# A change to a kernel

A Trainium2 kernel in raw Bass. Each change is traced through the code before it is run; then its result is given, and at the end why.

## The inputs

The reference program's inputs, by name, type and shape:

~~~text
x: float32 [6250, 256]
src: int32 [200000]
dst: int32 [200000]
edge_weight: float32 [200000]
L0_gnn_W: float32 [256, 256]
L0_mix_Wq: float32 [256, 256]
L0_mix_Wkv: float32 [512, 256]
L0_mix_Wproj: float32 [256, 256]
L0_mix_bproj: float32 [256]
L0_ffn_W_fx: float32 [256, 512]
L0_ffn_b_fx: float32 [512]
L0_ffn_W_x: float32 [256, 512]
L0_ffn_b_x: float32 [512]
L0_ffn_W_slice: float32 [64, 64]
L0_ffn_b_slice: float32 [64]
L0_ffn_W_q: float32 [64, 64]
L0_ffn_W_k: float32 [64, 64]
L0_ffn_W_v: float32 [64, 64]
L0_ffn_W_out: float32 [512, 256]
L0_ffn_b_out: float32 [256]
L0_ffn_temperature: float32 [1, 8, 1, 1]
L1_gnn_c1_w1: float32 [256, 256]
L1_gnn_c1_b1: float32 [256]
L1_gnn_c1_w2: float32 [256, 256]
L1_gnn_c1_b2: float32 [256]
L1_gnn_c1_g: float32 [256]
L1_gnn_c1_b: float32 [256]
L1_gnn_bn1_g: float32 [256]
L1_gnn_bn1_b: float32 [256]
L1_gnn_c2_w1: float32 [256, 256]
L1_gnn_c2_b1: float32 [256]
L1_gnn_c2_w2: float32 [256, 256]
L1_gnn_c2_b2: float32 [256]
L1_gnn_c2_g: float32 [256]
L1_gnn_c2_b: float32 [256]
L1_gnn_bn2_g: float32 [256]
L1_gnn_bn2_b: float32 [256]
L1_mix_wq: float32 [256, 256]
L1_mix_wk: float32 [256, 256]
L1_mix_wv: float32 [256, 256]
L1_mix_wo: float32 [256, 256]
L1_mix_bo: float32 [256]
L1_mix_ln_k_g: float32 [64]
L1_mix_ln_k_b: float32 [64]
L1_mix_ln_v_g: float32 [64]
L1_mix_ln_v_b: float32 [64]
L1_ffn_gamma: float32 [256]
L1_ffn_beta: float32 [256]
L1_ffn_Wr: float32 [256, 8]
L1_ffn_br: float32 [8]
L1_ffn_W1: float32 [8, 256, 512]
L1_ffn_b1: float32 [8, 512]
L1_ffn_W2: float32 [8, 512, 256]
L1_ffn_b2: float32 [8, 256]
~~~

## The kernel

This version passes the check below. Parts that the changes do not touch are left out, as marked.

~~~python
import concourse.bass as bass
from concourse import mybir
from contextlib import ExitStack, contextmanager
F32 = mybir.dt.float32
I32 = mybir.dt.int32
I16 = mybir.dt.int16
BF16 = mybir.dt.bfloat16
ALU = mybir.AluOpType
ACT = mybir.ActivationFunctionType
AX = mybir.AxisListType
P = 128
NODES = 6250
EDGES = 200000
C = 256
KC = C // P
# ... lines 16 to 18 left out
SUB = 8
TRIPS = -(-EDGES // (P * SUB * 4))
GROUPS = 4 * TRIPS
WINDOW = 64
# ... lines 23 to 25 left out
SUB_EDGES = 104
CHUNKS = 4 * SUPERS
# ... lines 28 to 33 left out
VIRTUAL = 4 * SLOTS
DENSE_FROM = HYBRID_TRIPS * 4 * P * SUB
EPS = 1e-5
HEADS0, HD0 = 8, 32
SLICES, SH = 64, 8
HEADS1, HD1 = 4, 64
# ... lines 40 to 46 left out
    def __init__(self, scalar, vector, tensor):
        self.scalar, self.vector, self.tensor = scalar, vector, tensor
# ... lines 49 to 57 left out
def pipelined(engine, head, tail, ahead=1, middle=None, late=None):
# ... lines 59 to 62 left out
    def step(t, u, i, then):
        head(t + ahead, then, i)
        if middle:
            middle(t, u, P)
        if late:
            late(t + ahead, then, i)
        tail(t, u, P)
# ... lines 70 to 114 left out
    def step(t, u):
        head_a(t + 1, 1 - u)
        tail_a(t, u)
        head_b(t + 1, 1 - u)
        tail_b(t, u)
# ... lines 120 to 141 left out
        def sem(name):
            sems.append(ctx.enter_context(nc.semaphore(name)))
            return sems[-1]
        sb = lambda name, shape, dt=F32: ctx.enter_context(nc.sbuf_tensor(name, shape, dt))
        pb = lambda name, shape=(P, 512), dt=F32: ctx.enter_context(nc.psum_tensor(name, list(shape), dt))
# ... lines 147 to 149 left out
            def _(pool):
                for s in sems:
                    pool.sem_clear(s)
# ... lines 153 to 158 left out
def setup_stage(nc, k):
    DC = CHUNKS * SUB
    E = SUB_EDGES
    with stage(nc) as (sb, pb, sem):
        dst = sb("dst", [P, GROUPS * SUB], I32)
        part = sb("part", [P, 2, GROUPS * SUB], I32)
# ... lines 165 to 331 left out
                def step(instruction):
                    instruction.then_inc(s_key, 1)
                    s[0] += 1
                    dve.wait_ge(s_key, s[0])
# ... lines 336 to 381 left out
        self.rows = sb(f"{name}_rows", [P, 2, SUB, C])
        self.hot = sb(f"{name}_hot", [P, 2, SUB, WINDOW])
        self.by_node = [sb(f"{name}_by_node{j}", [WINDOW, C]) for j in range(2)]
        self.total = [pb(f"{name}_total{j}") for j in range(2)]
# ... lines 386 to 461 left out
class Dense:
    def __init__(self, nc, k, name, weighted, s_added, sb, pb, sem):
        self.nc, self.k, self.weighted, self.s_added = nc, k, weighted, s_added
        E = SUB_EDGES
        spare = k.x[:, :, :].rearrange("p t c -> p (t c)")
        place = [0]
        def cut(n):
            place[0] += n
            return spare[:, place[0] - n:place[0]]
        self.block = cut(TILES * VIRTUAL).rearrange("p (t v) -> p t v", v=VIRTUAL)
        self.uses, self.before = ((0, 1, 0, 1), (-2, -1, 0, 1)) if weighted else ((0, 1, 2, 0), (-1, -3, -2, 0))
# ... lines 473 to 484 left out
        self.bank = [pb(f"{name}_bank{b}") for b in range(3)]
# ... lines 486 to 509 left out
    def make_hot(self, dve, s, c):
# ... lines 511 to 520 left out
        over = lambda buf: buf[:, mine].unsqueeze(1).to_broadcast([E, P, SUB])
# ... lines 522 to 558 left out
    def multiply(self, pe, s, first, last):
# ... lines 560 to 563 left out
        for t in range(first, last):
            product = self.nc.tensor.matmul(self.out[0:VIRTUAL, 0:C], self.block[:, t, :], self.k.rows[:, t, :], start=(t == 0), stop=(t == TILES - 1))
# ... lines 566 to 582 left out
class Late:
    def __init__(self, nc, k, name, g, d, sem):
        self.nc, self.k, self.name, self.g, self.d = nc, k, name, g, d
        spare = k.x[:, :, :].rearrange("p t c -> p (t c)")
        place = [0]
        def cut(n):
            place[0] += n
            return spare[:, place[0] - n:place[0]]
        n = 2 * CHUNKS * SUB
        self.left, self.low, self.weight = (cut(n) for f in range(3))
        self.block = cut(TILES * SLOTS).rearrange("p (t v) -> p t v", v=SLOTS)
# ... lines 594 to 597 left out
        self.s_load, self.s_v, self.s_p = (sem(f"{name}_late_{n}") for n in ("loaded", "vector", "tensor"))
# ... lines 599 to 627 left out
    def vector(self, dve, added):
        nc, k, d = self.nc, self.k, self.d
        def body(w, c, values):
# ... lines 631 to 633 left out
            nc.vector.tensor_tensor(self.low_hot, k.low_id[:, :, :], self.low[:, mine].unsqueeze(1).to_broadcast([P, P, SUB]), ALU.is_equal).then_inc(self.s_v, 1)
            dve.wait_ge(self.s_v, v + 1)
            if d.weighted:
                nc.vector.tensor_tensor(self.low_hot, self.low_hot, self.weight[:, mine].unsqueeze(1).to_broadcast([P, P, SUB]), ALU.mult).then_inc(self.s_v, 1)
# ... lines 638 to 642 left out
            dve.wait_ge(self.s_p, p)
# ... lines 644 to 646 left out
            dve.wait_ge(self.s_p, p + 1)
            nc.vector.tensor_copy(self.by_slot, d.out[0:SLOTS, 0:C]).then_inc(self.s_v, 1)
            dve.wait_ge(self.s_p, p + 2)
# ... lines 650 to 656 left out
    def tensor(self, pe):
        nc, k, d = self.nc, self.k, self.d
        def body(w, c, values):
            v, = values
            pe.wait_ge(self.s_v, v + 4)
            for b in range(3):
                last = fill_bank(nc, d.bank[b], b, self.code_hot, [self.low_hot])
            last.then_inc(self.s_p, 1)
# ... lines 665 to 667 left out
            last.then_inc(self.s_p, 1)
            pe.wait_ge(self.s_v, v + 6)
            carry(pe, k)
            for a in range(KC):
                last = nc.tensor.transpose(d.out[:, C + a * SLOTS:C + (a + 1) * SLOTS], self.by_slot[:, a * P:(a + 1) * P], k.ident[0:SLOTS, 0:SLOTS])
            last.then_inc(self.s_p, 1)
            pe.wait_ge(self.s_v, v + 7)
            carry(pe, k)
# ... lines 676 to 681 stand in the diff
    cuts = (0, 12, 24, 37, TILES)
# ... lines 683 to 691 left out
    with nc.Block() as block:
        @block.sync
        def _(sp):
            g.load_edges(sp, 0, 0)
            d.load_codes(sp, 0)
            work.load(sp, 0, 0, P)
# ... lines 698 to 711 left out
        def _(pool):
            g.gather(pool)
# ... lines 714 to 779 left out
        def _(pe):
# ... lines 781 to 785 left out
            def body(i, tiles, more):
# ... lines 787 to 799 left out
                of_tile(tiles, 1, work.tensor, pe, 0)
                d.multiply(pe, i, cuts[3], cuts[4])
                of_tile(tiles, 1, work.tensor, pe, 1)
# ... lines 803 to 811 left out
                of_tile(tiles, 1, work.tensor, pe, 2)
                if more:
                    d.build(pe, i + 1, 2)
                of_tile(tiles, 1, work.tensor, pe, 3)
                if more:
# ... lines 817 to 823 stand in the diff
    k.carried = ctx.enter_context(nc.semaphore("carried_waits"))
# ... lines 825 to 828 left out
    k.window_id = sb("window_id", [P, WINDOW])
# ... lines 830 to 832 left out
    k.ident = sb("ident", [P, P])
    k.ones = sb("ones", [P, P])
    k.half = sb("half", [P, 1])
    k.zero_b = sb("zero_b", [P, P], BF16)
    k.zero_wide = sb("zero_wide", [P, 512], BF16)
# ... lines 838 to 859 left out
    k.rows = wide[:, n:n + TILES * C].rearrange("p (t c) -> p t c", c=C)
# ... lines 861 to 865 left out
    def step(instruction):
        instruction.then_inc(s_step, 1)
        done[0] += 1
        dve.wait_ge(s_step, done[0])
# ... lines 870 to 877 left out
def row_scale(nc, pool, k, s_step, s_rstd):
    pool.wait_ge(s_step, MOMENTS)
    nc.gpsimd.tensor_tensor(k.rstd[:, :], k.moment[:, 0, :], k.half[:, 0:1].to_broadcast([P, TILES]), ALU.pow).then_inc(s_rstd, 1)
# ... lines 881 to 887 left out
            def _(dve):
                with dve.Fori(0, TILES) as t:
                    row_stats(nc, k, t).then_inc(s_stats, 1)
                dve.wait_ge(s_stats, TILES)
                row_moments(nc, dve, k, s_step)
            @block.gpsimd
            def _(pool):
                row_scale(nc, pool, k, s_step, s_rstd)
def keys_stage(nc, k):
    with stage(nc) as (sb, pb, sem):
# ... lines 898 to 908 left out
        kv = [pb(f"ky_kv{u}") for u in range(2)]
        context = pb("ky_context")
        keysum = pb("ky_keysum")
# ... lines 912 to 914 left out
        s_w, s_done, s_ctx, s_m = (sem(f"ky_{n}") for n in ("weights_loaded", "context_ready", "context_masked", "mix_ready"))
        s_xn, s_turned, s_xt, s_row, s_kv, s_neg, s_exp, s_val, s_key, s_sum = (sem(f"ky_{n}") for n in (
            "rows_ready", "rows_turned", "turned_copied", "table_row", "kv_ready", "negative_ready",
            "exp_ready", "value_copied", "key_ready", "context_added"))
        with nc.Block() as block:
# ... lines 920 to 978 left out
            def _(pe):
# ... lines 980 to 996 left out
                def products(t, u, rows):
# ... lines 998 to 1001 left out
                    for a in range(KC):
                        half = slice(a * P, (a + 1) * P)
                        last = nc.tensor.matmul(context[:, half], val[u][0:rows, half], key[u][0:rows, half], start=False, stop=stop,
                                                skip_group_check=True)
# ... lines 1006 to 1013 left out
class Attention0:
    def __init__(self, nc, k, sb, pb, sem):
        self.nc, self.k = nc, k
        spare = k.slices[:, :, :].rearrange("p q c -> p (q c)")
# ... lines 1018 to 1032 left out
        self.s_w = sem("at_weights_loaded")
# ... lines 1034 to 1043 left out
            def _(sp):
                sp.dma_start(self.wq, k.ins["L0_mix_WqT"].rearrange("(k p) n -> p k n", p=P)).then_inc(self.s_w, 16)
                sp.dma_start(self.bias, k.ins["L0_mix_bproj"].partition_broadcast(P)).then_inc(self.s_w, 16)
                sp.wait_ge(self.s_w, 32)
# ... lines 1048 to 1077 left out
    def vector(self, dve, step, t, u, rows):
        nc = self.nc
        by_head = lambda ap: ap.rearrange("p (h d) -> p h d", h=HEADS0)
        neg, exp, phi, prod, qn, den = self.neg, self.exp, self.phi, self.prod, self.qn, self.den
        if step == 1:
# ... lines 1083 to 1089 left out
            nc.vector.tensor_reduce(den[:, 0, :], by_head(prod[:, :]), AX.X, ALU.add).then_inc(self.s_den_sum, 1)
# ... lines 1091 to 1096 left out
            nc.vector.tensor_tensor(by_head(qn[:, :]), by_head(phi[:, :]), den[:, 2, :].unsqueeze(2).to_broadcast([P, HEADS0, HD0]), ALU.mult).then_inc(self.s_qn, 1)
# ... lines 1098 to 1103 left out
    def tensor(self, pe, step, t, u, rows):
# ... lines 1105 to 1117 left out
        if step == 2:
            pe.wait_ge(self.s_qn, t + 1)
            pe.wait_ge(self.s_qnt, t + 1)
            for a in range(KC):
                last = nc.tensor.transpose(self.q_turned[:, a * P:(a + 1) * P], self.qn[:, a * P:(a + 1) * P], k.ident[:, :])
            last.then_inc(self.s_qt, 1)
        if step == 3:
            pe.wait_ge(self.s_qnt, t + 2)
            pe.wait_ge(self.s_x, t + 1)
            for a in range(KC):
                last = nc.tensor.matmul(self.out, self.qn_t[:, a, :], k.mix0[:, a, :], start=(a == 0), stop=(a == KC - 1))
# ... lines 1129 to 1135 stand in the diff
        wg = sb("fu_wg", [P, KC, C])
        agg_t = [sb(f"fu_sums_t{u}", [P, KC, P]) for u in range(2)]
        out = [pb(f"fu_out{u}") for u in range(2)]
        s_w = sem("fu_weights_loaded")
# ... lines 1140 to 1144 left out
            def _(sp):
                sp.dma_start(wg[:, :, :], k.ins["L0_gnn_W"].rearrange("(k p) n -> p k n", p=P)).then_inc(s_w, 16)
                for r in range(TILES // PART):
                    sp.dma_start(k.x[:, r * PART:(r + 1) * PART, :],
                                 k.x_dram[r * PART * P:(r + 1) * PART * P, :].rearrange("(t p) c -> p t c", p=P)).then_inc(s_x_in[r], 16)
            @block.gpsimd
            def _(pool):
                row_scale(nc, pool, k, s_step, s_rstd)
# ... lines 1153 to 1173 left out
            def _(act):
                start_at_two(act, s_agg)
                def head(t, u, i):
                    free(act, s_out, t)
                    nc.scalar.activation(agg_t[u][:, :, :], nodes(k, t), ACT.Copy).then_inc(s_agg, 1)
                pipelined(act, head, no_tail)
# ... lines 1180 to 1203 left out
        s_w, s_clip, s_inv, s_wide, s_mat, s_b = (sem(f"sl_{n}") for n in ("loaded", "clipped", "inverted", "bias_wide", "products", "bias_summed"))
        with nc.Block() as block:
            @block.sync
            def _(sp):
                sp.dma_start(wx_t[:, :, :], k.ins["L0_ffn_W_xT"].rearrange("(q p) c -> p q c", p=P)).then_inc(s_w, 16)
                sp.dma_start(pair[:, :], k.ins["pair_slice"]).then_inc(s_w, 16)
                sp.dma_start(bx[:, :], k.ins["L0_ffn_b_x4"]).then_inc(s_w, 16)
                sp.dma_start(b_slice[:, :], k.ins["b_slice8"].partition_broadcast(P)).then_inc(s_w, 16)
                sp.dma_start(temp[:, :], k.ins["temperature"].partition_broadcast(P)).then_inc(s_w, 16)
# ... lines 1213 to 1241 left out
def slices_stage(nc, k, token, logits):
    with stage(nc) as (sb, pb, sem):
# ... lines 1244 to 1252 left out
        s_one, s_xn, s_turned, s_xt, s_lg, s_biased, s_top, s_off, s_exp, s_sum, s_inv, s_soft, s_kept, s_tok, s_xk = (sem(f"sw_{n}") for n in (
            "ones_set", "rows_ready", "rows_turned", "turned_copied", "logits_ready", "bias_added", "maximum_ready", "maximum_subtracted",
            "exp_ready", "exp_summed", "sum_inverted", "softmax_ready", "softmax_kept", "tokens_added", "rows_copied"))
        by_head = lambda ap: ap.rearrange("p (h g) -> p h g", h=SH)
# ... lines 1257 to 1259 left out
            def _(pool):
                start_at_two(pool, s_kept)
                def head(t, u, i):
                    pass
                def tail(t, u, rows):
                    ready(pool, s_soft, t)
                    nc.gpsimd.tensor_copy(at(k.soft, t), soft[u][:, :]).then_inc(s_kept, 1)
                pipelined(pool, head, tail)
# ... lines 1268 to 1341 left out
def slice_attention(nc, k, token, ps):
    with stage(nc) as (sb, pb, sem):
# ... lines 1344 to 1365 left out
        s_w, s_v, s_p, s_a = (sem(f"sa_{n}") for n in ("weights_loaded", "vector_steps", "tensor_steps", "exp_steps"))
        V, T = 20, 8
        with nc.Block() as block:
            @block.sync
            def _(sp):
                sp.dma_start(w_fx[:, :, :], k.ins["L0_ffn_W_fx"].rearrange("(k p) n -> p k n", p=P)).then_inc(s_w, 16)
                sp.dma_start(b_fx[:, :, :].rearrange("p q d -> p (q d)"), k.ins["L0_ffn_b_fx"].partition_broadcast(P)).then_inc(s_w, 16)
                sp.dma_start(pairs[:, :, :], k.ins["pair_qkv"].rearrange("i p d -> p i d")).then_inc(s_w, 16)
                sp.dma_start(w_out[:, :, :], k.ins["L0_ffn_W_out"].rearrange("(q p) c -> p q c", p=P)).then_inc(s_w, 16)
                sp.dma_start(mask[:, :], k.ins["blocks64"]).then_inc(s_w, 16)
# ... lines 1376 to 1384 left out
                    def step(instruction):
                        instruction.then_inc(s_v, 1)
                        done[0] += 1
                        dve.wait_ge(s_v, done[0])
# ... lines 1389 to 1422 left out
            def _(act):
                for q in range(4):
                    act.wait_ge(s_v, 2 + V * q + 14)
                    nc.scalar.activation(ex[:, :], sc[:, :], ACT.Exp).then_inc(s_a, 1)
            @block.tensor
            def _(pe):
                pe.wait_ge(s_w, 80)
                for q in range(4):
# ... lines 1431 to 1435 left out
                    last.then_inc(s_p, 1)
# ... lines 1437 to 1439 left out
                    last.then_inc(s_p, 1)
                    pe.wait_ge(s_v, base + 7)
                    nc.tensor.transpose(ps[0][:, 0:P], st[:, :], k.ident[:, :]).then_inc(s_p, 1)
# ... lines 1443 to 1445 left out
                    nc.tensor.matmul(ps[1][:, 2 * P:3 * P], st_t[:, :], pairs[:, 2, :], start=True, stop=True).then_inc(s_p, 1)
                    pe.wait_ge(s_v, base + 11)
                    nc.tensor.matmul(ps[0][:, 0:P], q_t[:, :], k_t[:, :], start=True, stop=True).then_inc(s_p, 1)
                    pe.wait_ge(s_v, base + 17)
                    nc.tensor.transpose(ps[1][:, 0:P], att[:, :], k.ident[:, :]).then_inc(s_p, 1)
                    pe.wait_ge(s_v, base + 18)
                    nc.tensor.matmul(ps[0][:, 0:P], v[:, :], att_t[:, :], start=True, stop=True).then_inc(s_p, 1)
                    pe.wait_ge(s_v, base + 19)
                    nc.tensor.matmul(ps[1][:, 0:C], o_t[:, :], w_out[:, q, :], start=True, stop=True).then_inc(s_p, 1)
def second_update_stage(nc, k):
    with stage(nc) as (sb, pb, sem):
# ... lines 1457 to 1461 left out
        s_w, s_zeros, s_kept = (sem(f"su_{n}") for n in ("bias_loaded", "zeros_stored", "x_stored"))
        s_soft, s_turned, s_copied, s_out, s_add, s_x, s_stats, s_step, s_rstd = (sem(f"su_{n}") for n in (
            "softmax_copied", "softmax_turned", "turned_copied", "out_ready", "out_added", "x_updated", "stats_ready", "moment_steps", "rstd"))
        with nc.Block() as block:
            @block.sync
            def _(sp):
                sp.dma_start(bias[:, :], k.ins["L0_ffn_b_out"].partition_broadcast(P)).then_inc(s_w, 16)
                sp.dma_start(k.expert_in.rearrange("(s p) c -> p s c", p=P),
                             k.zero_wide[:, :].bitcast(F32).unsqueeze(1).to_broadcast([P, SLOT_TILES, C])).then_inc(s_zeros, 16)
# ... lines 1471 to 1477 left out
            def _(pool):
                start_at_two(pool, s_soft)
                def head(t, u, i):
                    free(pool, s_turned, t)
                    nc.gpsimd.tensor_copy(soft[u][:, :], at(k.soft, t)).then_inc(s_soft, 1)
                pipelined(pool, head, no_tail)
                row_scale(nc, pool, k, s_step, s_rstd)
# ... lines 1485 to 1500 left out
            def _(act):
                start_at_two(act, s_copied)
                def head(t, u, i):
                    ready(act, s_turned, t)
                    free(act, s_out, t)
                    nc.scalar.activation(soft_t[u][:, :, :].rearrange("p k n -> p (k n)"), turned[u][:, :], ACT.Copy).then_inc(s_copied, 1)
                pipelined(act, head, no_tail)
            @block.tensor
            def _(pe):
                start_at_two(pe, s_turned, s_out)
                def head(t, u, i):
                    ready(pe, s_soft, t)
                    free(pe, s_copied, t)
                    for a in range(4):
                        last = nc.tensor.transpose(turned[u][:, a * P:(a + 1) * P], soft[u][:, a * P:(a + 1) * P], k.ident[:, :])
                    last.then_inc(s_turned, 1)
                def tail(t, u, rows):
# ... lines 1518 to 1520 left out
                        last = nc.tensor.matmul(out[u][:, 0:C], soft_t[u][:, q, :], k.slices[:, q, :], start=(q == 0), stop=(q == 3))
# ... lines 1522 to 1539 stand in the diff
            "scale_ready", "kv_ready", "product_added"))
        with nc.Block() as block:
            @block.sync
            def _(sp):
                sp.dma_start(self.w, k.ins["L1_mix_wkvT"].rearrange("(k p) n -> p k n", p=P)).then_inc(self.s_w, 16)
# ... lines 1545 to 1551 stand in the diff
    def load(self, sp, t, u, rows):
        if not isinstance(t, int) or t > 0:
            sp.wait_ge(self.s_turned, t)
        sp.dma_start(self.rows_in[u][:, :], tile_rows(self.k.normed, t)).then_inc(self.s_rows[u], 16)
    def scalar(self, act, step, t, u, rows):
# ... lines 1557 to 1560 left out
        if step == 1:
            act.wait_ge(self.s_eps, t + 1)
            nc.scalar.activation(self.rs[:, 1, :], self.rs[:, 0, :], ACT.Sqrt).then_inc(self.s_root, 1)
    def end_scalar(self, act):
# ... lines 1565 to 1572 stand in the diff
                last = nc.vector.bn_stats(bn[:, h, :], kv_ps[:, HD1 * h:HD1 * (h + 1)])
            last.then_inc(self.s_bn, 1)
            dve.wait_ge(self.s_bn, t + 1)
            carry(dve, self.k)
            for h in range(8):
                last = nc.vector.bn_aggr(mv[:, h, :], bn[:, h, :])
            last.then_inc(self.s_mv, 1)
# ... lines 1580 to 1592 stand in the diff
            pe.wait_ge(self.s_rows[u], 8 * (t - u) + 16)
            pe.wait_ge(self.s_mid, t + 1)
            for a in range(KC):
                last = nc.tensor.transpose(self.turned[:, a * P:(a + 1) * P], self.rows_in[u][:, a * P:(a + 1) * P], k.ident[:, :])
            last.then_inc(self.s_turned, 1)
        if step == 1:
            pe.wait_ge(self.s_t, t + 2)
            for a in range(KC):
                last = nc.tensor.matmul(self.kv_ps[:, :], self.rows_t[:, a, :], self.w[:, a, :], start=(a == 0), stop=(a == KC - 1))
# ... lines 1602 to 1619 stand in the diff
        b1 = sb("ta_b1", [P, C])
        xn = [sb(f"ta_xn{u}", [P, C]) for u in range(2)]
# ... lines 1622 to 1627 left out
        s_w = sem("ta_weights_loaded")
        s_xn, s_turned, s_xt, s_h, s_pre, s_row = (sem(f"ta_{n}") for n in (
            "rows_ready", "rows_turned", "turned_copied", "products_ready", "bias_added", "table_row"))
        with nc.Block() as block:
# ... lines 1632 to 1662 left out
            def _(act):
# ... lines 1664 to 1668 left out
                def tail(t, u, rows):
                    ready(act, s_pre, t)
                    nc.scalar.activation(at(k.rows, t), pre[u][:, :], ACT.Relu).then_inc(s_row, 1)
                pipelined(act, head, tail, ahead=2)
            @block.tensor
            def _(pe):
                start_at_two(pe, s_turned, s_h)
                pe.wait_ge(s_w, 32)
                def head(t, u, i):
                    ready(pe, s_xn, t)
                    free(pe, s_xt, t)
                    for a in range(KC):
                        last = nc.tensor.transpose(turned[u][:, a * P:(a + 1) * P], xn[u][:, a * P:(a + 1) * P], k.ident[:, :])
                    last.then_inc(s_turned, 1)
                def tail(t, u, rows):
                    ready(pe, s_xt, t)
                    free(pe, s_pre, t)
                    for a in range(KC):
# ... lines 1687 to 1693 stand in the diff
        place[0] += n
# ... lines 1695 to 1707 stand in the diff
        t2 = by_half(cut(KC * P))
# ... lines 1709 to 1715 stand in the diff
                sp.dma_start(wq[:, :, :], k.ins["L1_mix_wq"].rearrange("(k p) n -> p k n", p=P)).then_inc(s_w, 16)
                sp.dma_start(wo[:, :, :], k.ins["L1_mix_woT"].rearrange("(k p) n -> p k n", p=P)).then_inc(s_w, 16)
                sp.dma_start(key_rows[:, 0, :], k.ins["key_g2"].partition_broadcast(P)).then_inc(s_w, 16)
                sp.dma_start(key_rows[:, 1, :], k.ins["key_b2"].partition_broadcast(P)).then_inc(s_w, 16)
                sp.dma_start(val_cols, k.ins["val_gb2"]).then_inc(s_w, 16)
# ... lines 1721 to 1730 stand in the diff
                    part = slice(a * P, (a + 1) * P)
                    gk, bk = key_rows[:, 0, :], key_rows[:, 1, :]
                    gv, bv = val_cols[:, 0:1], val_cols[:, 1:2]
                    done = [9 * a]
                    def step(instruction):
# ... lines 1736 to 1746 stand in the diff
                    dve.wait_ge(s_p, a + 1)
                    step(nc.vector.tensor_copy(half[:, a, :], ps[0][:, a * C:(a + 1) * C]))
                dve.wait_ge(s_p, KC + 1)
# ... lines 1750 to 1759 stand in the diff
                    nc.tensor.matmul(ps[0][:, a * C:(a + 1) * C], kv_t[:, a, :], wo[:, a, :], start=True, stop=True).then_inc(s_p, 1)
# ... lines 1761 to 1764 left out
                last.then_inc(s_p, 1)
def node_stats_scale(nc, k, name, stats, gamma, beta, scale, shift):
    with stage(nc) as (sb, pb, sem):
        mv = sb(f"{name}_mv", [P, KC, 2])
        par = sb(f"{name}_par", [P, 2, KC])
        tmp = sb(f"{name}_tmp", [P, 3, KC])
        s_w, s_v, s_p = (sem(f"{name}_{n}") for n in ("parameters", "vector_steps", "pool_steps"))
        with nc.Block() as block:
            @block.sync
            def _(sp):
                sp.dma_start(par[:, 0, :], gamma).then_inc(s_w, 16)
                sp.dma_start(par[:, 1, :], beta).then_inc(s_w, 16)
            @block.gpsimd
            def _(pool):
                pool.wait_ge(s_v, 1)
                nc.gpsimd.tensor_scalar(tmp[:, 0, :], mv[:, :, 1], EPS, None, ALU.add).then_inc(s_p, 1)
                pool.wait_ge(s_p, 1)
                nc.gpsimd.tensor_tensor(tmp[:, 1, :], tmp[:, 0, :], k.half[:, 0:1].to_broadcast([P, KC]), ALU.pow).then_inc(s_p, 1)
            @block.vector
            def _(dve):
# ... lines 1785 to 1788 left out
                dve.wait_ge(s_p, 2)
                nc.vector.tensor_tensor(scale, tmp[:, 1, :], par[:, 0, :], ALU.mult).then_inc(s_v, 1)
                dve.wait_ge(s_v, 2)
                nc.vector.tensor_tensor(tmp[:, 2, :], scale, mv[:, :, 0], ALU.mult).then_inc(s_v, 1)
                dve.wait_ge(s_v, 3)
                nc.vector.tensor_tensor(shift, par[:, 1, :], tmp[:, 2, :], ALU.subtract)
def convolve_stage(nc, k, name, w2_in, b2_in, gamma1, beta1, gamma2, beta2, scale, shift, last=False):
    CHUNK = 448
    CHUNKS = PADDED // CHUNK
    SHORT = NODES - (CHUNKS - 1) * CHUNK
    chunk = lambda c: k.sums_t[:, :, c * CHUNK:(c + 1) * CHUNK] if isinstance(c, int) else k.sums_t[:, :, bass.ds(c * CHUNK, CHUNK)]
    with stage(nc) as (sb, pb, sem):
# ... lines 1801 to 1806 left out
        s_w = sem(f"{name}_weights_loaded")
# ... lines 1808 to 1851 left out
        with nc.Block() as block:
            @block.scalar
            def _(act):
                for c in range(CHUNKS):
                    for a in range(KC):
                        part = chunk(c)[:, a, :]
                        last = nc.scalar.activation(part, part, ACT.Relu, bias=shift1[:, a:a + 1], scale=scale1[:, a:a + 1])
                    last.then_inc(s_y, 1)
            @block.vector
            def _(dve):
                for c in range(CHUNKS):
                    dve.wait_ge(s_y, c + 1)
                    for a in range(KC):
                        nc.vector.bn_stats(stats[:, a, c, :], chunk(c)[:, a, 0:SHORT if c == CHUNKS - 1 else CHUNK])
        node_stats_scale(nc, k, f"{name}_bn2", stats, gamma2, beta2, scale[:, :], shift[:, :])
def table2_stage(nc, k, scale, shift):
    with stage(nc) as (sb, pb, sem):
# ... lines 1869 to 1874 left out
        s_w, s_h, s_out, s_pre, s_row = (sem(f"tb_{n}") for n in ("weights_loaded", "h_ready", "out_ready", "bias_added", "table_row"))
        with nc.Block() as block:
# ... lines 1877 to 1887 left out
            def _(dve):
                start_at_two(dve, s_pre, s_row)
                dve.wait_ge(s_w, 32)
                def tail(t, u, rows):
# ... lines 1892 to 1894 left out
                    nc.vector.tensor_scalar(at(k.rows, t), pre[u][:, :], 0.0, None, ALU.max).then_inc(s_row, 1)
# ... lines 1896 to 1916 left out
class Mix1:
    def __init__(self, nc, k, sb, pb, sem):
# ... lines 1919 to 1923 left out
        bank, spare = pb("as_bank"), pb("as_spare")
        self.turned, self.out = bank[:, 0:C], spare[:, 0:C]
        self.s_w = sem("as_bias_loaded")
# ... lines 1927 to 1933 left out
            def _(sp):
                sp.dma_start(self.bias, k.ins["L1_mix_bo"].partition_broadcast(P)).then_inc(self.s_w, 16)
                sp.wait_ge(self.s_w, 16)
# ... lines 1937 to 1968 left out
    def tensor(self, pe, step, t, u, rows):
        nc, k = self.nc, self.k
        if step == 0:
            pe.wait_ge(self.s_rows[u], 8 * (t - u) + 16)
            pe.wait_ge(self.s_t, t + 1)
            for a in range(KC):
                last = nc.tensor.transpose(self.turned[:, a * P:(a + 1) * P], self.rows_in[u][:, a * P:(a + 1) * P], k.ident[:, :])
            last.then_inc(self.s_turned, 1)
        if step == 1:
# ... lines 1978 to 1980 left out
                last = nc.tensor.matmul(self.out, self.rows_t[:, a, :], k.mix1[:, a, :], start=(a == 0), stop=(a == KC - 1))
# ... lines 1982 to 1988 stand in the diff
        res = [sb(f"tu_res{u}", [P, C]) for u in range(2)]
# ... lines 1990 to 1994 left out
            def _(pool):
                row_scale(nc, pool, k, s_step, s_rstd)
# ... lines 1997 to 2034 left out
def router_stage(nc, k):
    E = EXPERTS
# ... lines 2037 to 2047 left out
        s_w = sem("ro_weights_loaded")
# ... lines 2049 to 2052 left out
            def _(sp):
                sp.dma_start(wr[:, :, :], k.ins["L1_ffn_Wr"].rearrange("(k p) n -> p k n", p=P)).then_inc(s_w, 16)
                sp.dma_start(br[:, :], k.ins["L1_ffn_br"].partition_broadcast(P)).then_inc(s_w, 16)
                sp.dma_start(gb[:, 0, :], k.ins["L1_ffn_gamma"].partition_broadcast(P)).then_inc(s_w, 16)
                sp.dma_start(gb[:, 1, :], k.ins["L1_ffn_beta"].partition_broadcast(P)).then_inc(s_w, 16)
            @block.gpsimd
            def _(pool):
                start_at_two(pool, s_kept)
                def head(t, u, i):
                    ready(pool, s_xn, t)
                    nc.gpsimd.tensor_copy(at(k.rows, t), xn[u][:, :]).then_inc(s_kept, 1)
                pipelined(pool, head, no_tail)
# ... lines 2065 to 2083 left out
            def _(act):
                start_at_two(act, s_xt)
                def head(t, u, i):
                    ready(act, s_turned, t)
                    free(act, s_lg, t)
                    nc.scalar.activation(xt[u][:, :, :].rearrange("p k n -> p (k n)"), turned[u][:, 0:C], ACT.Copy).then_inc(s_xt, 1)
                pipelined(act, head, no_tail)
# ... lines 2091 to 2108 left out
def place_rows(nc, k, logit):
    E = EXPERTS
    wide3 = [P, TILES, E]
    with stage(nc) as (sb, pb, sem):
        rank, cmp, exp, gates, mask, pos = (sb(f"pl_{n}", wide3) for n in ("rank", "cmp", "exp", "gates", "mask", "pos"))
        sums = [sb(f"pl_sums{u}", wide3) for u in range(2)]
# ... lines 2115 to 2117 left out
        before = sb("pl_before", [P, P])
# ... lines 2119 to 2123 left out
        earlier = pb("pl_earlier")
        in_tile = pb("pl_in_tile")
        s_v, s_e, s_c, s_m, s_p = (sem(f"pl_{n}") for n in ("vector_steps", "exp_ready", "constants", "mask_ready", "prefix_ready"))
        with nc.Block() as block:
            @block.vector
            def _(dve):
                done = [0]
                def step(instruction):
                    instruction.then_inc(s_v, 1)
                    done[0] += 1
                    dve.wait_ge(s_v, done[0])
# ... lines 2135 to 2162 left out
                total = sums[u]
# ... lines 2164 to 2187 left out
            def _(act):
                act.wait_ge(s_v, 2)
                nc.scalar.activation(exp[:, :, :], exp[:, :, :], ACT.Exp).then_inc(s_e, 1)
            @block.gpsimd
            def _(pool):
                nc.gpsimd.memset(before[:, :], 0.0).then_inc(s_c, 1)
                nc.gpsimd.iota(number[:, :], pattern=[[1, SLOT_TILES]], base=0, channel_multiplier=0,
                               allow_small_or_imprecise_dtypes=True).then_inc(s_c, 1)
                pool.wait_ge(s_c, 1)
                nc.gpsimd.affine_select(out=before[:, :], in_=before[:, :], compare_op=ALU.is_ge, fill=1.0, base=0,
                                        pattern=[[-1, P]], channel_multiplier=1).then_inc(s_c, 1)
            @block.tensor
            def _(pe):
                pe.wait_ge(s_m, 1)
                pe.wait_ge(s_c, 3)
                for bank, weights in ((earlier, before), (in_tile, k.ones)):
                    nc.tensor.matmul(bank[:, 0:TILES * E], weights[:, :], mask[:, :, :].rearrange("p t e -> p (t e)"),
                                     start=True, stop=True).then_inc(s_p, 1)
# ... lines 2206 to 2208 left out
        def cut(n):
            place[0] += n
            return k.wide[:, place[0] - n:place[0]]
# ... lines 2212 to 2214 left out
        s_w = sem("ex_weights_loaded")
# ... lines 2216 to 2223 left out
        def _(sp):
            for e in range(EXPERTS):
                sp.dma_start(w1[:, e], k.ins["L1_ffn_W1"][e].rearrange("(k p) n -> p k n", p=P)).then_inc(s_w, 16)
                sp.dma_start(b1[:, e], k.ins["L1_ffn_b1"][e].partition_broadcast(P)).then_inc(s_w, 16)
                sp.dma_start(w2[:, e], k.ins["L1_ffn_W2"][e].rearrange("(k p) n -> p k n", p=P)).then_inc(s_w, 16)
        @block.gpsimd
        def _(pool):
            for t in range(TILES):
                for r in range(2):
                    nc.gpsimd.indirect_dma_start(out=k.expert_in, out_offset=bass.IndirectOffsetOnAxis(ap=k.slot[:, t, r:r + 1], axis=0),
                                                 in_=k.rows[:, t, :], in_offset=None).then_inc(k.s_scattered, 16)
            pool.wait_ge(k.s_scattered, 2 * TILES * 16)
def multiply_stage(nc, k, cut, w1, w2, b1, b2, s_w):
    with stage(nc) as (sb, pb, sem):
        rows = [cut(C) for u in range(2)]
# ... lines 2239 to 2257 left out
            def _(sp):
                sp.dma_start(b2.rearrange("p e n -> p (e n)"), k.ins["L1_ffn_b2"].rearrange("e n -> (e n)").partition_broadcast(P)).then_inc(s_b2, 16)
                with sp.Fori(0, SLOT_TILES // 2) as i:
                    for u in range(2):
                        t = 2 * i + u
                        free(sp, s_turned, t)
                        sp.dma_start(rows[u], slots(k.expert_in, t)).then_inc(s_rows[u], 16)
# ... lines 2265 to 2352 left out
        both = [k.wide[:, (6 + u) * n:(7 + u) * n].rearrange("p (t c) -> p t c", t=ROUND) for u in range(2)]
        s_out = [sem(f"rt_stored{u}") for u in range(2)]
        s_slot, s_gate, s_one, s_both = (sem(f"rt_{n}") for n in ("slots_copied", "gates_copied", "one_added", "both_added"))
# ... lines 2356 to 2377 left out
            def _(act):
                act.sem_inc(s_both, 2 * ROUND)
                def copy_gates(r, u, i):
                    act.wait_ge(s_both, ROUND * r + ROUND)
                    nc.scalar.activation(gate[u][:, :, :], of_round(k.gate, r), ACT.Copy).then_inc(s_gate, 1)
                rounds(act, copy_gates)
# ... lines 2384 to 2481 left out
    spare = NODES + np.arange(CHUNKS * SUB * SUB_EDGES - EDGES + DENSE_FROM, dtype=np.int32) // 32
# ... lines 2483 to 2510 left out
~~~

## The check

Each version is built for the chip and then run in the instruction-level simulator with its race detector on. The run must end, and the outputs must be finite and agree with the reference within bounds. A version can fail by a data race, a semaphore race, a deadlock, NaN or inf, wrong values, a read of memory that it has not written, or a refusal by the build. The simulator fills memory that was never written with NaN and refuses most reads of bytes that still belong to an earlier tile.

## Change 1, to the kernel above

~~~diff
--- before.py
+++ after.py
@@ -676,6 +676,7 @@
         self.chunks(pe, "pe", (self.V_STEPS,), body)
 def hybrid_stage(nc, k, name, weighted, turn, sb, pb, sem, work):
     g = Gather(nc, k, name, weighted, turn, sb, pb, sem)
+    work = work(g)
     d = Dense(nc, k, name, weighted, g.s_added, sb, pb, sem)
     late = Late(nc, k, name, g, d, sem)
     PAIRS = TILES // 2
@@ -817,7 +818,7 @@
                     d.build(pe, i + 1, 3)
             iterations(pe, body)
             late.tensor(pe)
-    return d.bank
+    return d.bank, work
 BACK = 7
 def residents(nc, k, ctx):
     sb = lambda name, shape, dt=F32: ctx.enter_context(nc.sbuf_tensor(name, shape, dt))
@@ -1129,7 +1130,7 @@
             last.then_inc(self.s_out, 1)
 def layer0_sums_and_attention(nc, k):
     with stage(nc) as (sb, pb, sem):
-        hybrid_stage(nc, k, "e0", False, 0, sb, pb, sem, Attention0(nc, k, sb, pb, sem))
+        hybrid_stage(nc, k, "e0", False, 0, sb, pb, sem, lambda g: Attention0(nc, k, sb, pb, sem))
 def first_update_stage(nc, k):
     PART = 7
     with stage(nc) as (sb, pb, sem):
@@ -1522,18 +1523,19 @@
                     last.then_inc(s_out, 1)
                 pipelined(pe, head, tail)
 class Keys1:
-    def __init__(self, nc, k, sb, pb, sem):
+    def __init__(self, nc, k, sb, pb, sem, spare):
         self.nc, self.k = nc, k
+        self.key_sums = [bank[0:1, :] for bank in spare]
         self.w = k.slices[:, :, :].rearrange("p q c -> p (q c)").rearrange("p (a n) -> p a n", a=KC)
         self.rows_in = [sb(f"la_rows{u}", [P, C]) for u in range(2)]
         self.rows_t = sb("la_rows_t", [P, KC, P])
         self.bn = sb("la_bn", [P, 8, 6])
         self.mv = sb("la_mv", [P, 8, 2])
         self.rs = sb("la_rs", [P, 3, 8])
-        self.kv = sb("la_kv", [P, 2 * C])
+        self.kv = sb("la_kv", [P, 2 * KC, P + 1])
         self.kv_ps, self.product = pb("la_kv_ps"), pb("la_product")
         self.turned = self.kv_ps[:, 0:C]
-        self.s_w = sem("la_kv_weights_loaded")
+        self.s_w, self.s_one = sem("la_kv_weights_loaded"), sem("la_ones_set")
         self.s_rows = [sem(f"la_rows_loaded{u}") for u in range(2)]
         self.s_turned, self.s_t, self.s_ps, self.s_bn, self.s_mv, self.s_eps, self.s_mid, self.s_root, self.s_rs, self.s_kv, self.s_sum = (sem(f"la_{n}") for n in (
             "row_turned", "turned_copied", "kv_products", "bn_ready", "variance_ready", "eps_added", "mean_subtracted", "root_ready",
@@ -1545,7 +1547,12 @@
                 sp.wait_ge(self.s_w, 16)
             @block.tensor
             def _(pe):
-                nc.tensor.matmul(self.product[:, 0:C + 2 * KC], k.zero_b[:, :], k.zero_wide[:, 0:C + 2 * KC], start=True, stop=False, skip_group_check=True)
+                nc.tensor.matmul(self.product[:, 0:KC * (P + 1)], k.zero_b[:, :], k.zero_wide[:, 0:KC * (P + 1)], start=True, stop=False, skip_group_check=True)
+                for sums in self.key_sums:
+                    nc.tensor.matmul(sums, k.zero_b[:, 0:1], k.zero_wide[:, 0:P], start=True, stop=False, skip_group_check=True)
+            @block.vector
+            def _(dve):
+                nc.vector.memset(self.kv[:, :, P:P + 1], 1.0).then_inc(self.s_one, 1)
     def start_tensor(self, pe):
         for s in (self.s_turned, self.s_t, self.s_ps, self.s_mid, self.s_sum):
             pe.sem_inc(s, 1)
@@ -1565,8 +1572,8 @@
         pass
     def vector(self, dve, step, t, u, rows):
         nc, kv, kv_ps, bn, mv, rs = self.nc, self.kv, self.kv_ps, self.bn, self.mv, self.rs
-        by_head = lambda ap: ap.rearrange("p (h d) -> p h d", d=HD1)
-        over = lambda ap: ap.unsqueeze(2).to_broadcast([P, 8, HD1])
+        by_head = kv[:, :, 0:P].rearrange("p q (h d) -> p q h d", d=HD1)
+        over = lambda ap: ap.rearrange("p (q h) -> p q h", q=2 * KC).unsqueeze(3).to_broadcast([P, 2 * KC, P // HD1, HD1])
         if step == 1:
             dve.wait_ge(self.s_ps, t + 2)
             for h in range(8):
@@ -1580,13 +1587,13 @@
             dve.wait_ge(self.s_mv, t + 1)
             nc.vector.tensor_scalar(rs[:, 0, :], mv[:, :, 1], EPS, None, ALU.add).then_inc(self.s_eps, 1)
             dve.wait_ge(self.s_sum, t + 1)
-            nc.vector.tensor_tensor(by_head(kv[:, :]), by_head(kv_ps[:, :]), over(mv[:, :, 0]), ALU.subtract).then_inc(self.s_mid, 1)
+            nc.vector.tensor_tensor(by_head, kv_ps[:, :].rearrange("p (q h d) -> p q h d", q=2 * KC, d=HD1), over(mv[:, :, 0]), ALU.subtract).then_inc(self.s_mid, 1)
         if step == 2:
             dve.wait_ge(self.s_root, t + 1)
             nc.vector.reciprocal(rs[:, 2, :], rs[:, 1, :]).then_inc(self.s_rs, 1)
             dve.wait_ge(self.s_rs, t + 1)
             dve.wait_ge(self.s_mid, t + 2)
-            nc.vector.tensor_tensor(by_head(kv[:, :]), by_head(kv[:, :]), over(rs[:, 2, :]), ALU.mult).then_inc(self.s_kv, 1)
+            nc.vector.tensor_tensor(by_head, by_head, over(rs[:, 2, :]), ALU.mult).then_inc(self.s_kv, 1)
     def tensor(self, pe, step, t, u, rows):
         nc, k, kv, product = self.nc, self.k, self.kv, self.product
         if step == 0:
@@ -1602,18 +1609,18 @@
             last.then_inc(self.s_ps, 1)
         if step == 3:
             pe.wait_ge(self.s_kv, t + 1)
+            pe.wait_ge(self.s_one, 1)
             stop = rows == LAST
             for a in range(KC):
-                keys, values = kv[0:rows, a * P:(a + 1) * P], kv[0:rows, C + a * P:C + (a + 1) * P]
-                nc.tensor.matmul(product[:, a * P:(a + 1) * P], values, keys, start=False, stop=stop, skip_group_check=True)
-                nc.tensor.matmul(product[:, C + a:C + a + 1], values, k.ones[0:rows, 0:1], start=False, stop=stop, skip_group_check=True)
-                last = nc.tensor.matmul(product[:, C + KC + a:C + KC + a + 1], keys, k.ones[0:rows, 0:1], start=False, stop=stop, skip_group_check=True)
+                nc.tensor.matmul(product[:, a * (P + 1):(a + 1) * (P + 1)], kv[0:rows, KC + a, 0:P], kv[0:rows, a, :], start=False, stop=stop, skip_group_check=True)
+            for a in range(KC):
+                last = nc.tensor.matmul(self.key_sums[a], k.ones[0:rows, 0:1], kv[0:rows, a, 0:P], start=False, stop=stop, skip_group_check=True)
             last.then_inc(self.s_sum, 1)
 def layer1_sums_and_attention(nc, k):
     with stage(nc) as (sb, pb, sem):
-        keys = Keys1(nc, k, sb, pb, sem)
-        banks = hybrid_stage(nc, k, "e1", True, 1, sb, pb, sem, keys)
-        attention_matrix(nc, k, keys.product, banks)
+        spare = lambda g: [bank[:, C + KC * WINDOW:] for bank in g.total]
+        banks, keys = hybrid_stage(nc, k, "e1", True, 1, sb, pb, sem, lambda g: Keys1(nc, k, sb, pb, sem, spare(g)))
+        attention_matrix(nc, k, keys, banks)
 def table1_stage(nc, k):
     with stage(nc) as (sb, pb, sem):
         w = sb("ta_w", [P, KC, C])
@@ -1687,7 +1694,7 @@
                         last = nc.tensor.matmul(out[u][:, 0:C], xt[u][:, a, :], w[:, a, :], start=(a == 0), stop=(a == KC - 1))
                     last.then_inc(s_h, 1)
                 pipelined(pe, head, tail)
-def attention_matrix(nc, k, product, banks):
+def attention_matrix(nc, k, keys, banks):
     spare = k.x[:, :, :].rearrange("p t c -> p (t c)")
     place = [0]
     def cut(n):
@@ -1695,13 +1702,14 @@
         return spare[:, place[0] - n:place[0]]
     by_half = lambda ap: ap.rearrange("p (k n) -> p k n", k=KC)
     ps, keysum = banks[0:2], banks[2]
+    product = lambda a: keys.product[:, a * (P + 1):a * (P + 1) + P]
+    value_sums = lambda a: keys.product[:, a * (P + 1) + P:(a + 1) * (P + 1)]
     with stage(nc) as (sb, pb, sem):
         wq = by_half(cut(KC * C))
         wo = by_half(cut(KC * C))
         key_rows = by_half(cut(2 * P))
         val_cols = cut(2)
-        key_diag = by_half(cut(KC * P))
-        key_col = cut(KC)
+        key_row = cut(KC * P)[0:1, :]
         mask = cut(P)
         t0 = by_half(cut(KC * P))
         t1 = by_half(cut(KC * P))
@@ -1709,7 +1717,7 @@
         t3 = by_half(cut(KC * P))
         kv_t = by_half(cut(KC * P))
         half = by_half(cut(KC * C))
-        s_w, s_v, s_p, s_col, s_diag, s_sums = (sem(f"am_{n}") for n in ("weights_loaded", "vector_steps", "tensor_steps", "key_sums_copied", "key_sums_spread", "key_sums_ready"))
+        s_w, s_v, s_p, s_row, s_sums = (sem(f"am_{n}") for n in ("weights_loaded", "vector_steps", "tensor_steps", "key_sums_copied", "key_sums_spread"))
         with nc.Block() as block:
             @block.sync
             def _(sp):
@@ -1721,10 +1729,8 @@
                 sp.dma_start(mask, k.ins["blocks64"]).then_inc(s_w, 16)
             @block.vector
             def _(dve):
-                nc.vector.tensor_copy(key_col, product[:, C + KC:C + 2 * KC]).then_inc(s_col, 1)
-                dve.wait_ge(s_col, 1)
                 for a in range(KC):
-                    nc.vector.tensor_scalar(key_diag[:, a, :], k.ident[:, :], key_col[:, a:a + 1], None, ALU.mult).then_inc(s_diag, 1)
+                    nc.vector.tensor_copy(key_row[:, a * P:(a + 1) * P], keys.key_sums[a]).then_inc(s_row, 1)
                 dve.wait_ge(s_w, 96)
                 dve.wait_ge(s_sums, 1)
                 for a in range(KC):
@@ -1736,11 +1742,11 @@
                         instruction.then_inc(s_v, 1)
                         done[0] += 1
                         dve.wait_ge(s_v, done[0])
-                    step(nc.vector.tensor_scalar(t0[:, a, :], product[:, part], gv, None, ALU.mult))
+                    step(nc.vector.tensor_scalar(t0[:, a, :], product(a), gv, None, ALU.mult))
                     step(nc.vector.tensor_scalar(t1[:, a, :], keysum[:, part], bv, None, ALU.mult))
                     step(nc.vector.tensor_tensor(t0[:, a, :], t0[:, a, :], t1[:, a, :], ALU.add))
                     step(nc.vector.tensor_tensor(t0[:, a, :], t0[:, a, :], gk, ALU.mult))
-                    step(nc.vector.tensor_scalar(t2[:, a, 0:1], product[:, C + a:C + a + 1], gv, None, ALU.mult))
+                    step(nc.vector.tensor_scalar(t2[:, a, 0:1], value_sums(a), gv, None, ALU.mult))
                     step(nc.vector.scalar_tensor_tensor(t3[:, a, 0:1], bv, float(NODES), t2[:, a, 0:1], ALU.mult, ALU.add))
                     step(nc.vector.scalar_tensor_tensor(t1[:, a, :], bk, t3[:, a, 0:1], t0[:, a, :], ALU.mult, ALU.add))
                     step(nc.vector.scalar_tensor_tensor(kv_t[:, a, :], t1[:, a, :], 1.0 / NODES, mask, ALU.mult, ALU.mult))
@@ -1750,10 +1756,8 @@
                 nc.vector.tensor_copy(k.mix1[:, :, :].rearrange("p k n -> p (k n)"), ps[1][:, :])
             @block.tensor
             def _(pe):
-                pe.wait_ge(s_diag, KC)
-                for a in range(KC):
-                    last = nc.tensor.matmul(keysum[:, a * P:(a + 1) * P], k.ones[:, :], key_diag[:, a, :], start=True, stop=True)
-                last.then_inc(s_sums, 1)
+                pe.wait_ge(s_row, KC)
+                nc.tensor.matmul(keysum[:, 0:C], k.ones[0:1, :], key_row, start=True, stop=True).then_inc(s_sums, 1)
                 pe.wait_ge(s_w, 96)
                 for a in range(KC):
                     pe.wait_ge(s_v, 9 * a + 8)
@@ -1982,7 +1986,7 @@
             last.then_inc(self.s_out, 1)
 def layer1_second_sums(nc, k):
     with stage(nc) as (sb, pb, sem):
-        hybrid_stage(nc, k, "e2", True, 2, sb, pb, sem, Mix1(nc, k, sb, pb, sem))
+        hybrid_stage(nc, k, "e2", True, 2, sb, pb, sem, lambda g: Mix1(nc, k, sb, pb, sem))
 def third_update_stage(nc, k, scale, shift):
     with stage(nc) as (sb, pb, sem):
         h_t = [sb(f"tu_h_t{u}", [P, KC, P]) for u in range(2)]
~~~

### Trace

1. Hunks in order.
- `hybrid_stage`: `work = work(g)` runs after `Gather(...)` and before `Dense`. The stage now returns `d.bank, work`.
- `layer0_sums_and_attention` and `layer1_second_sums` pass lambdas.
- `Keys1.__init__`: a `spare` parameter, `self.key_sums` as partition 0 of two PSUM slices, `kv` reshaped to [P, 4, 129], and the semaphore `s_one`.
- The setup block: the zeroing of `product` covers 258 columns, two zeroing matmuls go to `key_sums`, and a memset sets column 128 of `kv` to 1.0.
- `vector`: four-dimensional views of `kv` and `kv_ps`.
- `tensor` step 3: a wait on `s_one`, two [128, 129] products, and two [1, 128] sums into `key_sums`.
- `layer1_sums_and_attention`: `spare` is `bank[:, C + KC * WINDOW:]` of `g.total`.
- `attention_matrix`: `key_row` replaces `key_diag` and `key_col`, `s_row` replaces `s_col` and `s_diag`, and one K=1 matmul does the spreading.

2. Names and calls. `Attention0` and `Mix1` are built when `work(g)` is called, before `d.load_codes` and `work.load` are traced, so `work` is an object by then. The two callers that ignore the return value are unharmed. Building after `Gather` only changes the order of allocation inside the same stage. The PSUM bank count is unchanged, since no `pb` call is added.

3. The `kv` layout. Four groups of 129 floats give 516 floats against 512, so growth is 16 bytes per partition. `kv[:, :, 0:P]` split into h=2, d=64 has steps 129, 64, 1 with counts 4, 2, 64: three free dimensions. The instruction's form has three 3-D patterns, and the partition is carried apart, so it fits. `over(mv[:, :, 0])` gives 4 by 2 by 64 with the last step 0, and head index 2q+h matches the old order. Keys are groups 0 and 1, values groups 2 and 3, as columns 0..255 and 256..511 were.

4. Who writes column 128 of `kv`? `nc.vector.memset(self.kv[:, :, P:P + 1], 1.0).then_inc(self.s_one, 1)` does, once. The loop's writes name only 0:P. The PE reads it through `kv[0:rows, a, :]` after `pe.wait_ge(self.s_one, 1)`, and nothing else increments that semaphore. Never-written bytes are not read here.

5. The `product` bank. Trip a=0 writes columns 0..128 and a=1 writes 129..257; the zero matmul spans `KC * (P + 1)` = 258. Stationary is `kv[.., KC + a, 0:P]` (M=128) and moving is 129 wide, under 512. Column 128 of each part is the value sum. `product(a)` reads 128 columns and `value_sums(a)` the next one. Bits set by the opening `start=True` stay set, because no printed line gives this bank another start. This half is sound.

6. The key sums. `C + KC * WINDOW` = 256 + 128 = 384, so `key_sums[j]` is partition 0, columns 384..511 of `total[j]`, bytes 1536..2047 of that 2 KiB bank. In bytes it fits, and it appears disjoint from a [WINDOW, C] sum in columns 0..255 and two turned blocks in 256..383. The question is whether disjoint columns are enough for a sum that stays open over all tiles.

7. Written bits. The setup matmul `nc.tensor.matmul(sums, k.zero_b[:, 0:1], k.zero_wide[:, 0:P], start=True, stop=False, ...)` clears the bits of the bank in quadrant 0, sets them on columns 384..511 and writes zeros. The tile sums then use `start=False`. The Trainium skill's PSUM page states that a matmul with the first flag clears the bits over the whole 2 KiB bank times the quadrants it writes, whatever columns it names, and that the next matmul without the flag overwrites where the bit is clear.

8. Does the gather start groups in `total[j]` during the same loop? Its matmuls are in the lines left out. Its printed shape is `by_node[j]` [WINDOW, C] with `hot` [P, 2, SUB, WINDOW] and `rows` [P, 2, SUB, C]: eight subgroups summed into 64 partitions, then evacuated, a fresh sum for each group. A fresh sum on set bits needs either a start or an intervening zeroing; the printed comparable code uses `start=(t == 0)`, and its transposes name no flag. The output covers partitions 0..63, thus quadrant 0, where `key_sums` lives.

9. By hand. Setup: bits of columns 384..511 set, data 0. First gather group into `total[0]`: start clears all 512 bits in quadrants 0 and 1, and data at 384..511 stays 0. Tile 0, step 3: `self.key_sums[0]` with `start=False` meets clear bits, overwrites with tile 0's sum and sets the bits. If another tile comes before the next start, it adds. Next group on `total[0]`: clear again. The following tile's sum overwrites everything gathered so far. In a middle trip the same occurs, and after the last tile partition 0 holds only the tiles since the last start in that bank, not all 49. The data stay finite.

10. Does the loss reach an output? `tensor_copy(key_row[:, a * P:(a + 1) * P], keys.key_sums[a])` feeds `keysum`, then `t1 = keysum * bv`, `t0 + t1`, `kv_t` and `k.mix1`. With a non-zero `val_gb2` second column, the attention matrix is wrong. If that column were near zero the error would shrink, but the inputs are not shown.

11. Same bank from another engine. The evacuation of `total[j]` into `by_node[j]` and the add of the turned blocks read quadrant 0 on another engine. Step 3 on the PE waits only on `s_kv` and `s_one`, neither of which the gather raises. Both banks are written on each tile, so a write may fall beside such a read: a bank conflict per bank and quadrant. The gather's PE waits and their placement are left out, so an order through them cannot be excluded from the page.

12. `attention_matrix`. `s_row` reaches 2 by two copies, and `pe.wait_ge(s_row, KC)` matches. Removed waits on `s_col` and `s_diag` go with removed producers. `k.ones[0:1, :]` and `key_row` [1, 256] give K=1, M=128, N=256 into `keysum[:, 0:C]`, both starting at partition 0. `s_sums` reaches 1 and the DVE waits for 1. The copies read PSUM after the block of `hybrid_stage` has ended. The spare area shrinks by 2 columns. No deadlock arises.

13. Weighing. The persistent key sum shares bank and quadrant with groups that must start afresh again and again, so its bits are cleared on every schedule and its partial sums are lost: finite but wrong values. The possible bank conflict of step 11 would be met sooner if the hidden waits leave it open, yet it rests on unseen lines. The forecast is wrong values, with the conflict as the second candidate.

Verdict before the run: it gives wrong values (chance of passing: 12 in 100).

### Result

The version failed with a data race.

~~~text
PsumBankConflict: PSUM bank conflict (core 0): Activation READ(e1_total0) and the earlier PE WRITE(e1_total0) both use PSUM bank 0, partitions 0-31, and nothing orders them: the earlier instruction is PE instruction #7416 and engine Activation is only synchronized with PE instructions through #7413.
Prior Instruction I-7387 :  PE Matmult out=[dt.float32@e1_total0_set+384:[[512, 1], [1, 128]]] in=[dt.float32@la_kv_set:[[516, 128], [1, 128]], dt.float32@ones_set:[[128, 128], [1, 1]]] start_tensor_calc=False stop_tensor_calc=False tile_size=(128, 32) tile_position=(0, 0) 
Current Instruction I-6920 : ACT Activation wait:S[e1_total_turned]>=R[Activation_tmp_6909] out=[dt.float32@e1_by_node0_set:[[256, 64], [1, 256]]] in=[dt.float32@e1_total0_set:[[512, 64], [1, 256]], 0, 1, 0] func=ActivationFunctionType.Copy  update:S[e1_total_copied]++1
~~~

## Trying a fix

Step 11 found it: PE #7416 (I-7387) writes `key_sums[0]` at `e1_total0` +384 while Activation I-6920, ordered only through #7413, reads that bank's partitions 0-31. Both sums need an unshared bank; this also removes step 9's hazard. `product` has 254 free columns, so they take two quadrants.

~~~diff
--- before.py
+++ after.py
@@ -1524,7 +1524,6 @@
                 pipelined(pe, head, tail)
 class Keys1:
-    def __init__(self, nc, k, sb, pb, sem, spare):
+    def __init__(self, nc, k, sb, pb, sem):
         self.nc, self.k = nc, k
-        self.key_sums = [bank[0:1, :] for bank in spare]
         self.w = k.slices[:, :, :].rearrange("p q c -> p (q c)").rearrange("p (a n) -> p a n", a=KC)
         self.rows_in = [sb(f"la_rows{u}", [P, C]) for u in range(2)]
@@ -1535,4 +1534,6 @@
         self.kv = sb("la_kv", [P, 2 * KC, P + 1])
         self.kv_ps, self.product = pb("la_kv_ps"), pb("la_product")
+        used = KC * (P + 1)
+        self.key_sums = [self.product[32 * a:32 * a + 1, used:used + P] for a in range(KC)]
         self.turned = self.kv_ps[:, 0:C]
         self.s_w, self.s_one = sem("la_kv_weights_loaded"), sem("la_ones_set")
@@ -1548,7 +1549,5 @@
             @block.tensor
             def _(pe):
-                nc.tensor.matmul(self.product[:, 0:KC * (P + 1)], k.zero_b[:, :], k.zero_wide[:, 0:KC * (P + 1)], start=True, stop=False, skip_group_check=True)
-                for sums in self.key_sums:
-                    nc.tensor.matmul(sums, k.zero_b[:, 0:1], k.zero_wide[:, 0:P], start=True, stop=False, skip_group_check=True)
+                nc.tensor.matmul(self.product[:, 0:used + P], k.zero_b[:, :], k.zero_wide[:, 0:used + P], start=True, stop=False, skip_group_check=True)
             @block.vector
             def _(dve):
@@ -1619,6 +1618,5 @@
 def layer1_sums_and_attention(nc, k):
     with stage(nc) as (sb, pb, sem):
-        spare = lambda g: [bank[:, C + KC * WINDOW:] for bank in g.total]
-        banks, keys = hybrid_stage(nc, k, "e1", True, 1, sb, pb, sem, lambda g: Keys1(nc, k, sb, pb, sem, spare(g)))
+        banks, keys = hybrid_stage(nc, k, "e1", True, 1, sb, pb, sem, lambda g: Keys1(nc, k, sb, pb, sem))
         attention_matrix(nc, k, keys, banks)
 def table1_stage(nc, k):
~~~

The key sums leave both `total` banks. In `product`, columns 258..385 fit within 512, one opening matmul zeroes all 386 columns and sets their written bits, and no printed line reads the bank before `attention_matrix`. The new risks are the column tile at partition 32 and the vector copy from partition 32 to partition 0, both at quadrant starts. A later fault in `attention_matrix` could still show, but its waits and shapes agree. Chance of passing: 82 in 100.

The patched version passed the check.

The run confirms that with both key sums in `product`, at partitions 0 and 32 of columns 258 to 385, no conflict shows and the outputs agree; the patched version was not run on a chip. The patch cures the fault and adds no wait. It gives up only the placement in the `total` banks; `work(g)` stays, though `Keys1` no longer needs `g`. That step 9's clears happened is not shown. An unshared bank was one cure and not strictly needed for the conflict: waits that order each key-sum matmul against the other engine's accesses to the `total` bank would also answer it (not run), though they would not stop a clear by a `start` of the gather.

## Why change 1 failed

The rule comes from the message and the Trainium skill's PSUM page: two engines must be ordered per bank and quadrant, whatever the columns. Before the change the key sums lay in `product`, which no other engine touches in the printed loop lines, so they needed no order with the gather. A chip could be harmed: the page reports a collision error and wrong data where such accesses overlap in time (not run).

The trace in hindsight. Step 11 reached the pair but left it open, and step 13 ranked it below wrong values. It assumed that an unseen wait might order the engines. The printed lines made that doubtful, though they could not settle it, since the gather's own waits are left out: `self.total` and `self.by_node` come in twos, the usual shape for emptying one bank while the other fills, and step 3 of `tensor` writes both banks on each tile behind two waits on semaphores that the gather does not raise. Step 13 had the order of discovery right, that an open conflict is met sooner: the race detector stops at the access, while lost sums show only when outputs are compared. Its error was to hold the conflict the less likely of the two because its lines were unseen, although the clears rested on unseen lines as well.

Step 8 inferred a start in the gather's groups and step 9 took repeated clears of `total[j]` as given, although the gather's flags are not printed, so "on every schedule" in step 13 was too strong. The reasoning from the skill page is sound if those groups use a start, which is likely; no run shows it (not run). The patched version does not have this second fault, because its key sums share no bank with the gather. The counts in steps 3, 5, 6 and 12 hold.

To carry over. When a change places a new accumulation in unused columns of a PSUM bank that another part of the kernel evacuates, check the waits between the new matmul and every other engine's access to the same bank and 32-partition quadrant, and check which `start` flags clear the bank's bits.
